# A change to a kernel

A Trainium2 kernel in raw Bass. Each change is traced through the code before it is run; then its result is given, and at the end why.

## The inputs

From the reference program:

~~~python
kernel_name = 'mk_xattn_ffn_d2_seqx_r8_d75ab4'
~~~

The reference program's inputs, by name, type and shape:

~~~text
x: float32 [4, 512, 128]
ctx_1024: float32 [4, 77, 128]
L0_xattn_Wq: float32 [128, 1024]
L0_xattn_Wk: float32 [128, 1024]
L0_xattn_Wv: float32 [128, 1024]
L0_xattn_Wo: float32 [1024, 128]
L0_ffn_Wq: float32 [512, 128]
L0_ffn_keys: float32 [4, 128, 2, 64]
L0_ffn_down_embed: float32 [2048, 128]
L0_ffn_up_embed: float32 [2048, 128]
L0_ffn_Wg: float32 [512, 128]
L0_ffn_Wu: float32 [512, 128]
L0_ffn_Wd: float32 [128, 512]
L1_xattn_fm_w: float32 [8, 8]
L1_xattn_fm_b: float32 [8]
L1_xattn_fc_w: float32 [128, 256]
L1_xattn_fc_b: float32 [128]
L1_ffn_gate_w: float32 [64, 128]
L1_ffn_gate_bias: float32 [64]
L1_ffn_We_gate: float32 [64, 128, 64]
L1_ffn_We_up: float32 [64, 128, 64]
L1_ffn_We_down: float32 [64, 64, 128]
L1_ffn_Ws_gate: float32 [128, 64]
L1_ffn_Ws_up: float32 [128, 64]
L1_ffn_Ws_down: float32 [64, 128]
~~~

## The kernel

This version passes the check below. Parts that the changes do not touch are left out, as marked.

~~~python
import concourse.bass as bass
from concourse import mybir
from contextlib import ExitStack
import numpy as np
F32 = mybir.dt.float32
F32R = mybir.dt.float32r
ALU = mybir.AluOpType
ACT = mybir.ActivationFunctionType
AX = mybir.AxisListType.X
P = 128
BATCH, SEQ, D = 4, 512, 128
TOKENS = BATCH * SEQ
TILES = TOKENS // P
PER_BATCH = SEQ // P
KEYS = 77
CTX = BATCH * KEYS
# ... lines 17 to 24 left out
ROWS = EXPERTS // SUBKEYS
E_CHUNKS = EXPERTS // P
INTER = 512
MOE_E, MOE_F = 64, 64
# ... lines 29 to 32 left out
class Memory:
    def __init__(self, nc, stack, name):
        self.nc, self.stack, self.name = nc, stack, name
    def sb(self, name, shape, dt=F32):
        return self.stack.enter_context(self.nc.sbuf_tensor(f"{self.name}_{name}", list(shape), dt))
    def bank(self, name):
        return self.stack.enter_context(self.nc.psum_tensor(f"{self.name}_{name}", [P, 512], F32))
    def sem(self, name):
        return self.stack.enter_context(self.nc.semaphore(f"{self.name}_{name}"))
class Chain:
    def __init__(self, eng, sem, base=0):
        self.eng, self.sem, self.base, self.n = eng, sem, base, 0
    def link(self, instruction):
        self.n += 1
# ... lines 47 to 56 stand in the diff
        self.stats_ready, self.moments_ready, self.sd_ready, self.rstd_ready, self.xn_ready, self.turned, self.kept = (
            m.sem(n) for n in ("stats_ready", "moments_ready", "sd_ready", "rstd_ready", "xn_ready", "xn_turned", "xn_kept"))
    def vector(self, dve):
        self.vector_moments(dve)
        for t in range(TILES):
# ... lines 62 to 71 stand in the diff
        if meanwhile:
            meanwhile()
        dve.wait_ge(self.sd_ready, 1)
        nc.vector.reciprocal(self.rstd[:, :], self.sd[:, :]).then_inc(self.rstd_ready, 1)
        dve.wait_ge(self.rstd_ready, 1)
    def vector_scale(self, t):
        scaled = self.nc.vector.tensor_scalar(self.xn[:, t, :], self.x[:, t, :], self.moments[:, t, 0:1], self.rstd[:, t:t + 1], ALU.subtract, ALU.mult)
        if t % 4 == 3:
            scaled.then_inc(self.xn_ready, 1)
    def scalar_deviation(self, act):
        act.wait_ge(self.moments_ready, 1)
# ... lines 83 to 101 stand in the diff
            norm.vector(dve)
        @block.scalar
        def _(act):
            norm.scalar_deviation(act)
            norm.scalar_keep(act)
# ... lines 107 to 113 stand in the diff
    turn_bank, out_bank = m.bank("turn"), m.bank("out")
    neg_top = m.sb("neg_top", [P, 2, HEADS])
    EXPS = 4
    exps = m.sb("exps", [P, EXPS, PADDED_KEYS])
    sums = m.sb("sums", [P, EXPS, HEADS])
    inverse = m.sb("inverse", [P, 2, HEADS])
    probsT = m.sb("probsT", [P, 2, KEY_CHUNKS, P])
    queries_ready = m.sem("queries_ready")
    CREDIT = 2
    AHEAD = 2
    scores_ready, neg_top_ready, exps_ready, inverse_ready, probs_ready = (
        m.sem(n) for n in ("scores_ready", "neg_top_ready", "exps_ready", "inverse_ready", "probs_ready"))
    ROUNDS = [range(4 * r, min(4 * r + 4, KEY_CHUNKS)) for r in range(3)]
    R = len(ROUNDS)
    turned, kept, out_ready, out_added, padded = (m.sem(n) for n in ("turned", "kept", "out_ready", "out_added", "padded"))
    block = stack.enter_context(nc.Block())
    def tile(b, k):
        return b + k // PER_BATCH, k % PER_BATCH, b * PER_BATCH + k
    def steps(eng, step):
        step(0, 0, True, False)
        with eng.Fori(0, BATCH - 1) as b:
            for k in range(1, PER_BATCH + 1):
                step(b, k, True, True)
        for k in range(1, PER_BATCH):
            step(BATCH - 1, k, k + AHEAD < PER_BATCH, True)
# ... lines 139 to 142 left out
    def _(pe):
        pe.sem_inc(turned, R * EXPS)
        pe.sem_inc(out_ready, CREDIT)
        pe.wait_ge(padded, 1)
        def scores(b, k):
# ... lines 148 to 151 left out
            for bank, col, cols, q, first in pieces:
                last = nc.tensor.matmul(scores_bank[k % 2][bank][:, col:col + cols], queries[:, q, P * j:P * j + P],
                                        keyT[:, bass.ds(batch * ALL_KEYS + first, cols)], start=True, stop=True)
            last.then_inc(scores_ready, 1)
        def turn(b, k, r):
# ... lines 157 to 159 left out
            pe.wait_ge(kept, n * R + (r + CREDIT))
            for i, c in enumerate(ROUNDS[r]):
                last = nc.tensor.transpose(turn_bank[:, P * i:P * i + P], exps[:, k % EXPS, P * c:P * c + P], ident[:, :])
            last.then_inc(turned, 1)
        def values(b, k, r):
            batch, j, n = tile(b, k)
            if r == 0:
                pe.wait_ge(kept, n * R + (R + CREDIT))
                pe.wait_ge(out_added, n + 1)
            for c in ROUNDS[r]:
                last = nc.tensor.matmul(out_bank[:, 0:D], probsT[:, k % 2, c, :], value[:, bass.ds((batch * KEY_CHUNKS + c) * D, D)],
# ... lines 171 to 183 left out
        for r in range(R):
            values(BATCH - 1, PER_BATCH - 1, r)
    @block.scalar
    def _(act):
        act.sem_inc(exps_ready, CREDIT)
        def fetch(batch):
            for q in range(CHUNKS):
                last = nc.scalar.activation(queries[:, q, :], source[:, q, bass.ds(batch * SEQ, SEQ)], ACT.Copy, scale=scale)
            last.then_inc(queries_ready, 1)
        def exponentials(b, k, more):
            batch, j, n = tile(b, k)
            act.wait_ge(neg_top_ready, n + 1)
            act.wait_ge(turned, n * R + R)
            for bank, (first, heads) in enumerate(BANK_HEADS):
                for i in range(heads):
                    h = first + i
                    last = nc.scalar.activation(exps[:, k % EXPS, KEYS * h:KEYS * h + KEYS],
                                                scores_bank[k % 2][bank][:, KEYS * i:KEYS * i + KEYS], ACT.Exp,
                                                bias=neg_top[:, k % 2, h:h + 1], accum_out=sums[:, k % EXPS, h:h + 1])
                if bank == 0 and j == PER_BATCH - AHEAD and more:
                    act.wait_ge(scores_ready, batch * PER_BATCH + PER_BATCH)
                    fetch(batch + 1)
            last.then_inc(exps_ready, 1)
        def step(b, k, ahead, before):
            exponentials(b, k, not (isinstance(b, int) and b == BATCH - 1))
# ... lines 209 to 211 left out
    def _(dve):
        dve.sem_inc(out_added, 1)
        dve.sem_inc(kept, CREDIT)
        def tops(b, k, banks=range(len(BANK_HEADS))):
            batch, j, n = tile(b, k)
            if 0 in banks:
                dve.wait_ge(scores_ready, n + 1)
            for bank in banks:
                first, heads = BANK_HEADS[bank]
                last = nc.vector.tensor_reduce(neg_top[:, k % 2, first:first + heads],
                                               scores_bank[k % 2][bank][:, 0:KEYS * heads].rearrange("p (h k) -> p h k", k=KEYS),
                                               AX, ALU.max, negate=True)
            if len(BANK_HEADS) - 1 in banks:
                last.then_inc(neg_top_ready, 1)
        def normalise(b, k):
# ... lines 227 to 231 left out
            nc.vector.tensor_tensor(e, e, inverse[:, k % 2, :].unsqueeze(2).broadcast_to([P, HEADS, KEYS]), ALU.mult).then_inc(probs_ready, 1)
        def keep(b, k, r):
            batch, j, n = tile(b, k)
            dve.wait_ge(turned, n * R + (r + 1 + R * EXPS))
            if r == 0:
                dve.wait_ge(out_ready, n + 1)
            chunks = len(ROUNDS[r])
            nc.vector.tensor_copy(probsT[:, k % 2, 4 * r:4 * r + chunks, :],
                                  turn_bank[:, 0:P * chunks].rearrange("p (c t) -> p c t", t=P)).then_inc(kept, 1)
        def add(b, k):
            batch, j, n = tile(b, k)
# ... lines 243 to 248 stand in the diff
                if ahead:
                    tops(b, k + AHEAD, [r])
            if not (isinstance(b, int) and b == BATCH - 1 and k == PER_BATCH - 1):
                normalise(b, k + 1)
            if before:
                add(b, k - 1)
        for k in range(AHEAD):
            tops(0, k)
        normalise(0, 0)
        steps(dve, step)
        add(BATCH - 1, PER_BATCH - 1)
class Early:
    SHAPES = dict(
        features=dict(fm=[P, 8], fb=[P, 1], fcT=[P, 2, D], by16=[P, 8], by8=[P, 16], sign=[P, 1], fcb=[P, D]),
        ffn=dict(wgT=[P, INTER], wuT=[P, INTER], wdT=[P, INTER // P, D], downT=[P, EXPERTS], up=[P, E_CHUNKS, D]),
        gating=dict(gate_w=[P, MOE_E], bias=[P, MOE_E], half_id=[P, MOE_E]))
    def __init__(self, m, io):
        self.io, self.tensors, self.loaded, self.needed = io, {}, {}, {}
        for stage, shapes in self.SHAPES.items():
            self.tensors[stage] = {name: m.sb(name, shape) for name, shape in shapes.items()}
            self.loaded[stage], self.needed[stage] = m.sem(f"{stage}_loaded"), 16 * len(shapes)
    def load(self, sp):
        for stage, tensors in self.tensors.items():
            for name, t in tensors.items():
# ... lines 273 to 282 stand in the diff
        kT, vT = m.sb("kT", [P, 8, CTX]), m.sb("vT", [P, 8, CTX])
        valueT = m.sb("valueT", [P, BATCH, PADDED_KEYS])
        banks = [m.bank(f"b{i}") for i in range(NB)]
        x_loaded, k_loaded, v_loaded, fold_loaded, ident_loaded, eps_ready, padded, zeroed = (
            m.sem(n) for n in ("x_loaded", "k_loaded", "v_loaded", "fold_loaded", "ident_loaded", "eps_ready", "padded", "zeroed"))
        proj, kv_kept, folded, keys_kept, values_kept, turned, turned_kept = (
            m.sem(n) for n in ("proj", "kv_kept", "folded", "keys_kept", "values_kept", "turned", "turned_kept"))
        TURNS = BATCH * KEY_CHUNKS // 4
        block = stack.enter_context(nc.Block())
        @block.sync
        def _(sp):
            sp.dma_start(wk[:, :], io["Wk"]).then_inc(k_loaded, 16)
            for w, name in ((wqT, "WqT"), (wo, "Wo")):
                for half in range(2):
                    rows = slice(64 * half, 64 * half + 64)
                    sp.dma_start(w[rows, half:HEADS:2, :], io[name][rows]).then_inc(fold_loaded, 16)
            sp.dma_start(x[:, :, :], io["x"]).then_inc(x_loaded, 16)
            sp.dma_start(ident[:, :], io["ident"]).then_inc(ident_loaded, 16)
            early.load(sp)
        @block.gpsimd
        def _(pool):
            nc.gpsimd.memset(eps[:, :], EPS).then_inc(eps_ready, 1)
            nc.gpsimd.memset(valueT[:, :, ALL_KEYS:PADDED_KEYS], 0.0).then_inc(padded, 1)
        @block.tensor
        def _(pe):
            for c in range(8):
                for i, w in enumerate((wk, wv)):
# ... lines 310 to 314 left out
                    nc.tensor.matmul(banks[n % NB][:, 0:CTX], w[:, P * c:P * c + P], ctxT[:, :], start=True, stop=True).then_inc(proj, 1)
            pe.wait_ge(fold_loaded, 64)
            pe.wait_ge(zeroed, 1)
            for h in range(HEADS):
                c = h // 2
                for i, (w, kv) in enumerate(((wqT, kT), (wo, vT))):
# ... lines 321 to 325 left out
                    nc.tensor.matmul(banks[n % NB][:, 0:CTX], w[:, h, :], kv[:, c, :], start=True, stop=True).then_inc(folded, 1)
            pe.wait_ge(ident_loaded, 16)
            norm.tensor(pe)
# ... lines 329 to 331 left out
            for t in range(TURNS):
                if t >= NB:
                    pe.wait_ge(turned_kept, t - NB + 1)
                for i in range(4):
                    b, c = (4 * t + i) // KEY_CHUNKS, (4 * t + i) % KEY_CHUNKS
                    last = nc.tensor.transpose(banks[t % NB][:, P * i:P * i + P], valueT[:, b, P * c:P * c + P], ident[:, :])
                last.then_inc(turned, 1)
        @block.scalar
        def _(act):
            act.dma_start(ctxT[:, :], io["ctxT"]).then_inc(k_loaded, 16)
            act.dma_start(wv[:, :], io["Wv"]).then_inc(v_loaded, 16)
            for n in range(16):
                act.wait_ge(proj, n + 1)
                nc.scalar.activation((kT, vT)[n % 2][:, n // 2, :], banks[n % NB][:, 0:CTX], ACT.Copy).then_inc(kv_kept, 1)
            act.wait_ge(eps_ready, 1)
            norm.scalar_deviation(act)
            keys = keyT[:, :].rearrange("p (b h k) -> p b h k", b=BATCH, h=HEADS)
            for n in range(0, 2 * HEADS, 2):
                act.wait_ge(folded, n + 1)
                nc.scalar.activation(keys[:, :, n // 2, :], banks[n % NB][:, 0:CTX].rearrange("p (b k) -> p b k", b=BATCH), ACT.Copy).then_inc(keys_kept, 1)
            norm.scalar_keep(act)
            keep_turned(nc, act, value, banks, turned, turned_kept, TURNS)
        @block.vector
        def _(dve):
# ... lines 356 to 359 left out
            dve.wait_ge(x_loaded, 16)
            norm.vector_moments(dve)
            values = valueT[:, :, 0:ALL_KEYS].rearrange("p b (h k) -> p b h k", h=HEADS)
            for n in range(1, 2 * HEADS, 2):
                dve.wait_ge(folded, n + 1)
                nc.vector.tensor_copy(values[:, :, n // 2, :], banks[n % NB][:, 0:CTX].rearrange("p (b k) -> p b k", b=BATCH)).then_inc(values_kept, 1)
                norm.vector_scale(n // 2)
def keep_turned(nc, act, value, banks, turned, turned_kept, turns):
# ... lines 368 to 389 stand in the diff
        minus_fm = m.sb("minus_fm", [P, 8])
        features = m.sb("features", [P, CH, CTX])
        valueT = m.sb("valueT", [P, BATCH, PADDED_KEYS])
        banks = [m.bank(f"b{i}") for i in range(NB)]
        loaded, sims_folded, sims_kept, minus_ready, spread_ready, z_ready, features_ready, keys_ready, folded, folded_kept, turned, turned_kept, padded = (
            m.sem(n) for n in ("loaded", "sims_folded", "sims_kept", "minus_ready", "spread_ready", "z_ready", "features_ready", "keys_ready", "folded",
                               "folded_kept", "turned", "turned_kept", "padded"))
        TURNS = BATCH * KEY_CHUNKS // 4
        half = 4 * KEYS
        block = stack.enter_context(nc.Block())
        @block.sync
        def _(sp):
            sp.dma_start(wq[:, :, :], io["ffn_wq"]).then_inc(loaded, 16)
            sp.dma_start(keysT[:, :, :], io["keysT"]).then_inc(loaded, 16)
# ... lines 404 to 407 left out
        def _(dve):
            def spread_out():
                nc.vector.tensor_scalar(minus_fm[:, :], fm[:, :], -1.0, None, ALU.mult).then_inc(minus_ready, 1)
                dve.wait_ge(minus_ready, 1)
                s4 = spread[:, :].rearrange("p (h s e) -> p h s e", h=HEADS, s=2)
                for s, w in enumerate((fm, minus_fm)):
                    nc.vector.tensor_tensor(s4[:, :, s, :], w[:, :].unsqueeze(1).broadcast_to([P, HEADS, 8]),
                                            by8[:, :].unsqueeze(2).broadcast_to([P, HEADS, 8]), ALU.mult)
                nc.vector.tensor_tensor(signed_bias[:, :], fb[:, :], sign[:, :], ALU.mult).then_inc(spread_ready, 1)
            early.wait(dve, "features")
            spread_out()
            def spread_keys():
                dve.wait_ge(features_ready, CH)
                k4 = keyT[:, :].rearrange("p (b h k) -> p b h k", b=BATCH, h=HEADS)
                f4 = features[:, :, :].rearrange("p c (b k) -> p c b k", b=BATCH)
                for b in range(BATCH):
                    for ch in range(CH):
                        last = nc.vector.tensor_tensor(k4[:, b, 8 * ch:8 * ch + 8, :],
                                                       f4[:, ch, b, :].unsqueeze(1).broadcast_to([P, 8, KEYS]),
                                                       by16[:, :].unsqueeze(2).broadcast_to([P, 8, KEYS]), ALU.mult)
                    last.then_inc(keys_ready, 1)
            norm.vector_moments(dve, spread_keys)
            for t in range(TILES):
                norm.vector_scale(t)
        @block.tensor
        def _(pe):
            early.wait(pe, "features")
            pe.wait_ge(spread_ready, 1)
            for ch in range(CH):
                nc.tensor.matmul(banks[ch][:, 0:CTX], spread[:, P * ch:P * ch + P], ctxT[:, :], start=True, stop=True).then_inc(z_ready, 1)
            pe.wait_ge(loaded, 32)
            for p in range(2):
                rows = slice(64 * p, 64 * p + 64)
                for h in range(SIM_HEADS):
                    last = nc.tensor.matmul(banks[2 + p][:, SUBKEYS * h:SUBKEYS * h + SUBKEYS], wq[rows, h, :], keysT[rows, h, :], start=True, stop=True)
                last.then_inc(sims_folded, 1)
            pe.wait_ge(sims_kept, 2)
            pe.wait_ge(features_ready, CH)
            for n in range(4 * BATCH):
# ... lines 447 to 450 left out
                nc.tensor.matmul(banks[n % NB][:, 0:half], fcT[:, i // 2, :], keyT[:, b * ALL_KEYS + half * i:b * ALL_KEYS + half * i + half],
                                 start=True, stop=True).then_inc(folded, 1)
            norm.tensor(pe)
            pe.wait_ge(folded_kept, 4 * BATCH)
            pe.wait_ge(padded, 1)
            for t in range(TURNS):
                if t >= NB:
                    pe.wait_ge(turned_kept, t - NB + 1)
                for i in range(4):
                    b, c = (4 * t + i) // KEY_CHUNKS, (4 * t + i) % KEY_CHUNKS
                    last = nc.tensor.transpose(banks[t % NB][:, P * i:P * i + P], valueT[:, b, P * c:P * c + P], ident[:, :])
                last.then_inc(turned, 1)
        @block.scalar
        def _(act):
            for ch in range(CH):
                act.wait_ge(z_ready, ch + 1)
                nc.scalar.activation(features[:, ch, :], banks[ch][:, 0:CTX], ACT.Exp, bias=signed_bias[:, 0:1]).then_inc(features_ready, 1)
            for p in range(2):
                act.wait_ge(sims_folded, p + 1)
                nc.scalar.activation(sim_w[:, p, :], banks[2 + p][:, :], ACT.Copy).then_inc(sims_kept, 1)
            norm.scalar_deviation(act)
            for n in range(4 * BATCH):
                act.wait_ge(folded, n + 1)
# ... lines 474 to 509 stand in the diff
        HALF = EXPERTS // 2
        HALF_ROWS, HALF_CHUNKS = ROWS // 2, E_CHUNKS // 2
        PAIR_T = 2 * P
        STREAMS = 3
        Y, X, TOPS = 0, SIM_HEADS * SUBKEYS, SIM_HEADS * (SUBKEYS + ROWS)
        WIDTH = TOPS + 2 * SIM_HEADS * TOPK
        tokens = m.sb("tokens", [P, 2, P])
        hidden = m.sb("hidden", [P, 2, INTER // P, PAIR_T])
# ... lines 518 to 527 left out
        kept = m.sb("kept", [P, 2, STREAMS, HALF])
        mixed = m.sb("mixed", [P, 2, HALF_CHUNKS, P])
        feed_bank = [m.bank(f"feed{i}") for i in range(3)]
        weight_bank = [[m.bank(f"weight{h}{i}") for i in range(2)] for h in range(2)]
        out_bank = m.bank("out")
        tokens_ready, sims_ready, shifted_ready, ex_ready, selected, diag_ready = (
            m.sem(n) for n in ("tokens_ready", "sims_ready", "shifted_ready", "ex_ready", "selected", "diag_ready"))
        FEEDS, SILUS = 12, 10
        feed_ready, silu_ready, hidden_ready = (m.sem(n) for n in ("feed_ready", "silu_ready", "hidden_ready"))
        prod_ready, prod_used, kept_ready, weight_ready, mixed_ready = (
            m.sem(n) for n in ("prod_ready", "prod_used", "kept_ready", "weight_ready", "mixed_ready"))
        out_ready, out_added, best_ready, own_ready, select_chain, keep_chain = (
            m.sem(n) for n in ("out_ready", "out_added", "best_ready", "own_ready", "select_chain", "keep_chain"))
        T = PER_BATCH
# ... lines 542 to 547 left out
        block = stack.enter_context(nc.Block())
        @block.tensor
        def _(pe):
            def sims(q, k):
                n = q * T + k
# ... lines 553 to 558 left out
                for bank in range(2):
                    last = nc.tensor.matmul(feed_bank[bank][:, :], tokens[:, k % 2, :], sim_w[:, bank, :], start=True, stop=True)
                last.then_inc(sims_ready, 1)
            def feed(q, i, steps=range(FEEDS)):
                pair = q * 2 + i
                group = xnT[:, bass.ds(pair * PAIR_T, PAIR_T)]
# ... lines 565 to 589 left out
            def mix_out(q, k, half):
                n = q * T + k
                if half == 0:
                    pe.wait_ge(out_added, n + 1)
# ... lines 594 to 616 left out
            early.wait(pe, "ffn")
# ... lines 618 to 628 left out
        def _(act):
            def fetch(q, k):
# ... lines 631 to 633 left out
                nc.scalar.activation(tokens[:, k % 2, :], xnT[:, bass.ds(n * P, P)], ACT.Copy).then_inc(tokens_ready, 1)
            def exponentials(q, k):
                n = q * T + k
                act.wait_ge(shifted_ready, n + 1)
                if k >= 2:
                    act.wait_ge(selected, n - 1)
                nc.scalar.activation(ex[:, k % 2, :], shifted[:, k % 2, :], ACT.Exp).then_inc(ex_ready, 1)
            def silus(q, i):
                pair = q * 2 + i
                for s in range(SILUS):
                    act.wait_ge(feed_ready, pair * FEEDS + (s + 1))
                    if s == 0 and not (isinstance(pair, int) and pair == 0):
                        act.wait_ge(out_added, pair * 2 - 1)
                    if s == 2:
                        act.wait_ge(mixed_ready, pair * 4 + (MIXED_CREDIT - 4))
                    bank = feed_bank[s % 3][:, :].rearrange("p (c t) -> p c t", t=PAIR_T)
                    dst = hidden[:, i % 2, 2 * s:2 * s + 2, :] if s < 2 else act_w[:, i % 2, 2 * (s - 2):2 * (s - 2) + 2, :]
                    nc.scalar.activation(dst, bank, ACT.Silu).then_inc(silu_ready, 1)
            def products(q, k):
                n = q * T + k
                act.wait_ge(ex_ready, n + 1)
                for half in range(2):
                    for h in range(MADE[half]):
                        act.wait_ge(prod_used, n * UNITS + (MADE[0] * half + (1, 3, 2, 4)[h]))
                        for a in range(HALF_ROWS):
                            row = X + ROWS * h + HALF_ROWS * half + a
                            last = nc.scalar.activation(prod[:, half, h, SUBKEYS * a:SUBKEYS * a + SUBKEYS],
                                                        ex[:, k % 2, Y + SUBKEYS * h:Y + SUBKEYS * h + SUBKEYS], ACT.Copy,
                                                        scale=ex[:, k % 2, row:row + 1])
                        last.then_inc(prod_ready, 1)
# ... lines 664 to 681 left out
        def _(pool):
            def diagonals(q, k):
# ... lines 684 to 690 left out
                nc.gpsimd.tensor_tensor(diag[:, k % 2, 1:STREAMS, :], ident[:, :].unsqueeze(1).broadcast_to([P, 2, P]),
                                        r[:, 2:4].unsqueeze(2).broadcast_to([P, 2, P]), ALU.mult).then_inc(diag_ready, 1)
# ... lines 693 to 700 left out
        def _(dve):
# ... lines 702 to 743 left out
            def keep_picked(q, k, half):
# ... lines 745 to 755 left out
                if own:
                    h, shape = SIM_HEADS - 1, [P, HALF_ROWS, SUBKEYS]
                    rows = X + ROWS * h + HALF_ROWS * half
                    tt(prod[:, half, h, :].rearrange("p (a k) -> p a k", k=SUBKEYS), ex[:, k % 2, rows:rows + HALF_ROWS].unsqueeze(2).broadcast_to(shape),
                       ex[:, k % 2, Y + SUBKEYS * h:Y + SUBKEYS * h + SUBKEYS].unsqueeze(1).broadcast_to(shape), ALU.mult).then_inc(own_ready, 1)
                both = kept[:, half, 0, :]
                threshold(both, 0).then_inc(prod_used, 1)
                threshold(prod[:, half, 1, :], 1).then_inc(keep_chain, 1)
                threshold(kept[:, half, 1, :], 2).then_inc(prod_used, 1)
# ... lines 765 to 769 left out
                last = threshold(kept[:, half, 2, :], 3)
# ... lines 771 to 781 left out
                nc.vector.scalar_tensor_tensor(unclipped_w[:, :, :], unclipped[:, :, :], -1.0, inverse[:, :].unsqueeze(1).broadcast_to([P, 2, SIM_HEADS]),
                                               op0=ALU.mult, op1=ALU.mult, accum_out=minus_sum[:, :]).then_inc(keep_chain, 1)
                dve.wait_ge(keep_chain, chain.base + (2 + extra))
                nc.vector.tensor_scalar(clip_add[:, :], minus_sum[:, :], float(SIM_HEADS), total[:, 0:1], ALU.add, ALU.mult).then_inc(keep_chain, 1)
                dve.wait_ge(keep_chain, chain.base + (3 + extra))
                tt(both[:, HALF - 1:HALF], both[:, HALF - 1:HALF], clip_add[:, :], ALU.add).then_inc(kept_ready, 1)
            def mix(q, k, half):
                n = q * T + k
# ... lines 790 to 797 left out
            def join(q, i):
                pair = q * 2 + i
                for s in range(2):
                    dve.wait_ge(feed_ready, pair * FEEDS + (SILUS + s + 1))
                    gates = hidden[:, i % 2, 2 * s:2 * s + 2, :]
                    tt(gates, gates,
                       feed_bank[(SILUS + s) % 3][:, :].rearrange("p (c t) -> p c t", t=PAIR_T), ALU.mult).then_inc(hidden_ready, 1)
            def add(q, k):
                n = q * T + k
# ... lines 807 to 812 stand in the diff
                if ahead and k % 2:
                    join(q, (k + 1) // 2)
                if before:
                    mix(q, k - 1, 1)
                keep_picked(q, k, 1)
                if ahead:
                    tops(q, k + 2)
# ... lines 820 to 825 stand in the diff
            dve.sem_inc(prod_used, UNITS)
            tops(0, 0)
            join(0, 0)
            tops(0, 1)
            step(0, 0, before=False)
            with dve.Fori(0, TILES // T - 1) as q:
                for k in range(1, T + 1):
                    step(q, k)
            for k in range(1, T):
# ... lines 835 to 840 stand in the diff
        combT = mk.sb("combT", [P, TOKENS], F32R)
        gate_w, bias, half_id = (early.tensors["gating"][n] for n in ("gate_w", "bias", "half_id"))
        m = Memory(nc, keep, "f1g")
        wide = [P, TILES, MOE_E]
        score, biased, masked, sel = (m.sb(n, wide) for n in ("score", "biased", "masked", "sel"))
        hi_lo = m.sb("hi_lo", [P, TILES, 2, MOE_E], F32R)
        tour = [m.sb(f"tour{i}", [P, TILES, GROUPS, 4]) for i in range(6)]
        group_score, group_top, mask = (m.sb(n, [P, TILES, GROUPS]) for n in ("group_score", "group_top", "mask"))
        picked = m.sb("picked", [P, TILES, 8])
        total, inverse = m.sb("total", [P, TILES]), m.sb("inverse", [P, TILES])
        chain, logits_ready, score_ready, comb_ready, gates_turned, comb_kept = (m.sem(n) for n in ("chain", "logits_ready", "score_ready", "comb_ready", "gates_turned", "comb_kept"))
        def gate_tensor(pe, logit_bank, turn_bank):
            early.wait(pe, "gating")
            for t in range(TILES):
                i = nc.tensor.matmul(logit_bank[t // 8][:, MOE_E * (t % 8):MOE_E * (t % 8) + MOE_E], xnT[:, P * t:P * t + P], gate_w[:, :], start=True, stop=True)
            i.then_inc(logits_ready, 1)
            pe.wait_ge(comb_ready, 1)
            for t in range(TILES):
                i = nc.tensor.transpose(turn_bank[t // 4][:, P * (t % 4):P * (t % 4) + P],
                                        hi_lo[:, t, :, :].rearrange("p s e -> p (s e)").bitcast(F32), ident[:, :])
            i.then_inc(gates_turned, 1)
        def gate_scalar(act, logit_bank, turn_bank):
# ... lines 863 to 867 left out
            for i in range(4):
                last = nc.scalar.activation(combT[:, 512 * i:512 * i + 512], turn_bank[i][:, :], ACT.Copy)
            last.then_inc(comb_kept, 1)
        def gate_vector(dve):
            k = Chain(dve, chain)
            tt, ts = nc.vector.tensor_tensor, nc.vector.tensor_scalar
            early.wait(dve, "gating")
            dve.wait_ge(score_ready, 1)
            k.link(tt(biased[:, :, :], score[:, :, :], bias[:, :].unsqueeze(1).broadcast_to(wide), ALU.add))
# ... lines 877 to 889 left out
            k.link(tt(group_score[:, :, :].rearrange("p t g -> p (t g)").unsqueeze(2), best[:, :, 0:1], next_[:, :, 0:1], ALU.add))
            for t in range(TILES):
                last = nc.vector.max(group_top[:, t, :], group_score[:, t, :])
            k.link(last)
            k.link(tt(mask[:, :, :], group_score[:, :, :], group_top[:, :, TOP_GROUPS - 1:TOP_GROUPS].broadcast_to([P, TILES, GROUPS]), ALU.is_ge))
            k.link(ts(mask[:, :, :], mask[:, :, :], 1.0, BIG, ALU.subtract, ALU.mult))
            k.link(tt(masked[:, :, :].rearrange("p t (g e) -> p (t g) e", e=GROUP_E), b3,
                      mask[:, :, :].rearrange("p t g -> p (t g)").unsqueeze(2).broadcast_to([P, TILES * GROUPS, GROUP_E]), ALU.add))
            for t in range(TILES):
# ... lines 899 to 909 left out
        with ExitStack() as stack:
# ... lines 911 to 919 left out
            one, one_ready = m.sb("one", [P, 1]), m.sem("one_ready")
            w_hi, w_lo = m.sb("w_hi", [P, 2, W], F32R), m.sb("w_lo", [P, 2, W], F32R)
            spread = m.sb("spread", [P, 2, 2, MOE_F], F32R)
# ... lines 923 to 928 left out
            raw_loaded = [m.sem(f"raw{i}_loaded") for i in range(2)]
            tok_hi_ready, tok_lo_ready, w_hi_ready, w_ready = (m.sem(n) for n in ("tok_hi_ready", "tok_lo_ready", "w_hi_ready", "w_ready"))
            g_ready, u_ready, c_ready, silu_ready, gu_ready, hid_ready, hi_ready, lo_ready, hid_used = (
                m.sem(n) for n in ("g_ready", "u_ready", "c_ready", "silu_ready", "gu_ready", "hid_ready", "hi_ready", "lo_ready", "hid_used"))
            y_ready, y_kept, turned, x_ready, stored = (m.sem(n) for n in ("y_ready", "y_kept", "turned", "x_ready", "stored"))
# ... lines 934 to 957 left out
            def _(pool):
# ... lines 959 to 968 left out
                with pool.Fori(0, LOOPS) as i:
                    for s in range(2):
# ... lines 971 to 974 left out
                        nc.gpsimd.tensor_copy(spread[:, slot, :, :], half_id[:, bass.ds((i * 2 + s) * 2, 2)].unsqueeze(2).broadcast_to([P, 2, MOE_F])).then_inc(w_ready, 1)
            @block.tensor
            def _(pe):
# ... lines 978 to 1030 left out
                for g in range(NG):
# ... lines 1032 to 1037 left out
                    last.then_inc(turned, 1)
            @block.scalar
            def _(act):
# ... lines 1041 to 1045 left out
                def high(base, n, first=False):
# ... lines 1047 to 1049 left out
                    nc.scalar.activation(hid_hi[:, n % RING, :], hid[:, n % 2, :], ACT.Copy).then_inc(hi_ready, 1)
                def token_split():
                    for i in range(NG):
                        last = nc.scalar.activation(tok_hi[:, 512 * i:512 * i + 512], xnT[:, 512 * i:512 * i + 512], ACT.Copy)
# ... lines 1054 to 1069 left out
                for g in range(NG):
                    act.wait_ge(y_ready, g + 1)
                    nc.scalar.activation(yT[:, 512 * g:512 * g + 512], y_bank[g][:, :], ACT.Copy).then_inc(y_kept, 1)
            @block.vector
            def _(dve):
# ... lines 1075 to 1087 left out
                def token_split():
                    dve.wait_ge(tok_hi_ready, 1)
                    nc.vector.tensor_tensor(tok_lo[:, :], xnT[:, :], tok_hi[:, :].bitcast(F32), ALU.subtract).then_inc(tok_lo_ready, 1)
# ... lines 1091 to 1103 left out
                gate_vector(dve)
                steps(dve, first_step, step, last_step)
                for g in range(NG):
                    dve.wait_ge(turned, g + 1)
                    nc.vector.tensor_copy(x[:, 4 * g:4 * g + 4, :], t_bank[:, :].rearrange("p (t d) -> p t d", t=4)).then_inc(x_ready, 1)
def program(nc, io, out, stop=9):
    with ExitStack() as stack:
        m = Memory(nc, stack, "main")
        x = m.sb("x", [P, TILES, D])
# ... lines 1113 to 1134 stand in the diff
                stored = Memory(nc, s, "st").sem("stored")
                block = s.enter_context(nc.Block())
                @block.sync
                def _(sp):
                    sp.dma_start(out, x[:, :, :]).then_inc(stored, 16)
                    sp.wait_ge(stored, 16)
def kernel(**inputs):
    import numpy as np
    import concourse.bacc as bacc
# ... lines 1144 to 1146 left out
    pairs = np.concatenate([
        a["L1_ffn_We_gate"].reshape(PAIRS, 2, D, MOE_F).transpose(2, 0, 1, 3).reshape(D, PAIRS, P),
        a["L1_ffn_We_up"].reshape(PAIRS, 2, D, MOE_F).transpose(2, 0, 1, 3).reshape(D, PAIRS, P),
        a["L1_ffn_We_down"].reshape(PAIRS, P, D).transpose(1, 0, 2)], axis=2)
# ... lines 1151 to 1153 left out
    shared[0:MOE_F, 2 * P:2 * P + D] = a["L1_ffn_Ws_down"]
    laid = {
        "x": a["x"].reshape(TILES, P, D).transpose(1, 0, 2),
        "ctxT": a["ctx_1024"].reshape(CTX, D).T,
        "WqT": a["L0_xattn_Wq"].T.reshape(8, P, D).transpose(1, 0, 2),
        "Wk": a["L0_xattn_Wk"],
        "Wv": a["L0_xattn_Wv"],
        "Wo": a["L0_xattn_Wo"].reshape(8, P, D).transpose(1, 0, 2),
        "ffn_wq": a["L0_ffn_Wq"].reshape(2, SIM_HEADS, 64, D).transpose(0, 2, 1, 3).reshape(P, SIM_HEADS, D),
        "keysT": a["L0_ffn_keys"].transpose(2, 3, 0, 1).reshape(P, SIM_HEADS, SUBKEYS),
        "downT": a["L0_ffn_down_embed"].T,
        "up": a["L0_ffn_up_embed"].reshape(E_CHUNKS, P, D).transpose(1, 0, 2),
        "wgT": a["L0_ffn_Wg"].T,
        "wuT": a["L0_ffn_Wu"].T,
        "wdT": a["L0_ffn_Wd"].T.reshape(INTER // P, P, D).transpose(1, 0, 2),
        "fm": np.tile(a["L1_xattn_fm_w"].T, (16, 1)),
        "fb": np.tile(a["L1_xattn_fm_b"], 16).reshape(P, 1),
        "fcT": a["L1_xattn_fc_w"].T.reshape(2, P, D).transpose(1, 0, 2),
        "fcb": np.tile(a["L1_xattn_fc_b"], (P, 1)),
        "gate_w": a["L1_ffn_gate_w"].T,
        "bias": np.tile(a["L1_ffn_gate_bias"], (P, 1)),
        "pairs": pairs.reshape(D, PAIRS * 3 * P),
        "shared": shared,
        "ident": np.eye(P, dtype=np.float32),
# ... lines 1178 to 1184 left out
    io = {k: nc.dram_tensor(f"in_{k}", v.shape, F32, kind="ExternalInput").ap() for k, v in laid.items()}
    out = nc.dram_tensor("out_x", (P, TILES, D), F32, kind="ExternalOutput").ap()
    program(nc, io, out)
    r = run(nc, [{f"in_{k}": v for k, v in laid.items()}], core_ids=[0])
    got = r.results[0]["out_x"]
    return np.ascontiguousarray(got.transpose(1, 0, 2)).reshape(BATCH, SEQ, D)
~~~

## The check

Each version is built for the chip and then run in the instruction-level simulator with its race detector on. The run must end, and the outputs must be finite and agree with the reference within bounds. A version can fail by a data race, a semaphore race, a deadlock, NaN or inf, wrong values, a read of memory that it has not written, or a refusal by the build. The simulator fills memory that was never written with NaN and refuses most reads of bytes that still belong to an earlier tile.

## Change 1, to the kernel above

~~~diff
--- before.py
+++ after.py
@@ -47,10 +47,9 @@
         instruction.then_inc(self.sem, 1)
         self.eng.wait_ge(self.sem, self.base + self.n)
 class Norm:
-    def __init__(self, nc, m, x, xnT, ident, eps):
-        self.nc, self.x, self.xnT, self.ident, self.eps = nc, x, xnT, ident, eps
+    def __init__(self, nc, m, x, xnT, ident, eps, stats, stats_made=True):
+        self.nc, self.x, self.xnT, self.ident, self.eps, self.stats, self.stats_made = nc, x, xnT, ident, eps, stats, stats_made
         self.xn = m.sb("xn", [P, TILES, D])
-        self.stats = m.sb("stats", [P, TILES, 6])
         self.moments = m.sb("moments", [P, TILES, 2])
         self.sd, self.rstd = m.sb("sd", [P, TILES]), m.sb("rstd", [P, TILES])
         self.banks = [m.bank(f"xn_turned{i}") for i in range(2)]
@@ -62,10 +61,11 @@
             self.vector_scale(t)
     def vector_moments(self, dve, meanwhile=None):
         nc = self.nc
-        for t in range(TILES):
-            last = nc.vector.bn_stats(self.stats[:, t, :], self.x[:, t, :])
-        last.then_inc(self.stats_ready, 1)
-        dve.wait_ge(self.stats_ready, 1)
+        if not self.stats_made:
+            for t in range(TILES):
+                last = nc.vector.bn_stats(self.stats[:, t, :], self.x[:, t, :])
+            last.then_inc(self.stats_ready, 1)
+            dve.wait_ge(self.stats_ready, 1)
         for t in range(TILES):
             last = nc.vector.bn_aggr(self.moments[:, t, :], self.stats[:, t, :])
         last.then_inc(self.moments_ready, 1)
@@ -83,19 +83,23 @@
         self.nc.scalar.activation(self.sd[:, :], self.moments[:, :, 1], ACT.Sqrt, bias=self.eps[:, 0:1]).then_inc(self.sd_ready, 1)
     def tensor(self, pe):
         for g in range(4):
-            pe.wait_ge(self.xn_ready, g + 1)
-            if g >= 2:
-                pe.wait_ge(self.kept, g - 1)
-            for i in range(4):
-                last = self.nc.tensor.transpose(self.banks[g % 2][:, P * i:P * i + P], self.xn[:, 4 * g + i, :], self.ident[:, :])
-            last.then_inc(self.turned, 1)
+            self.tensor_group(pe, g)
+    def tensor_group(self, pe, g):
+        pe.wait_ge(self.xn_ready, g + 1)
+        if g >= 2:
+            pe.wait_ge(self.kept, g - 1)
+        for i in range(4):
+            last = self.nc.tensor.transpose(self.banks[g % 2][:, P * i:P * i + P], self.xn[:, 4 * g + i, :], self.ident[:, :])
+        last.then_inc(self.turned, 1)
     def scalar_keep(self, act):
         for g in range(4):
-            act.wait_ge(self.turned, g + 1)
-            self.nc.scalar.activation(self.xnT[:, 512 * g:512 * g + 512], self.banks[g % 2][:, :], ACT.Copy).then_inc(self.kept, 1)
-def layer_norm(nc, name, x, xnT, ident, eps):
+            self.scalar_keep_group(act, g)
+    def scalar_keep_group(self, act, g):
+        act.wait_ge(self.turned, g + 1)
+        self.nc.scalar.activation(self.xnT[:, 512 * g:512 * g + 512], self.banks[g % 2][:, :], ACT.Copy).then_inc(self.kept, 1)
+def layer_norm(nc, name, x, xnT, ident, eps, stats):
     with ExitStack() as stack:
-        norm = Norm(nc, Memory(nc, stack, name), x, xnT, ident, eps)
+        norm = Norm(nc, Memory(nc, stack, name), x, xnT, ident, eps, stats)
         block = stack.enter_context(nc.Block())
         @block.vector
         def _(dve):
@@ -107,7 +111,7 @@
         @block.tensor
         def _(pe):
             norm.tensor(pe)
-def attention(nc, m, stack, x, source, ident, keyT, value, scale, pieces):
+def attention(nc, m, stack, x, stats, source, ident, keyT, value, scale, pieces):
     CHUNKS = source.shape[1]
     queries = m.sb("queries", [P, CHUNKS, SEQ])
     scores_bank = [[m.bank(f"scores{s}{i}") for i in range(3)] for s in range(2)]
@@ -243,6 +247,8 @@
             dve.wait_ge(out_ready, n + 1 + CREDIT)
             row = x[:, bass.ds(n, 1), :].rearrange("p o d -> p (o d)")
             nc.vector.tensor_tensor(row, row, out_bank[:, 0:D], ALU.add).then_inc(out_added, 1)
+            dve.wait_ge(out_added, n + 2)
+            nc.vector.bn_stats(stats[:, bass.ds(n, 1), :].rearrange("p o s -> p (o s)"), row)
         def step(b, k, ahead, before):
             for r in range(R):
                 keep(b, k, r)
@@ -273,10 +279,10 @@
                 sp.dma_start(t[:], self.io[name]).then_inc(self.loaded[stage], 16)
     def wait(self, eng, stage):
         eng.wait_ge(self.loaded[stage], self.needed[stage])
-def dense_setup(nc, mk, io, x, xnT, ident, eps, ctxT, keyT, value, early):
+def dense_setup(nc, mk, io, x, stats, xnT, ident, eps, ctxT, keyT, value, early):
     with ExitStack() as stack:
         m = Memory(nc, stack, "a0s")
-        norm = Norm(nc, m, x, xnT, ident, eps)
+        norm = Norm(nc, m, x, xnT, ident, eps, stats, stats_made=False)
         NB = 6
         wqT, wo = m.sb("wqT", [P, HEADS, D]), m.sb("wo", [P, HEADS, D])
         wk, wv = m.sb("wk", [P, 1024]), m.sb("wv", [P, 1024])
@@ -368,22 +374,22 @@
     for t in range(turns):
         act.wait_ge(turned, t + 1)
         nc.scalar.activation(value[:, 4 * D * t:4 * D * t + 4 * D], banks[t % len(banks)][:, :], ACT.Copy).then_inc(turned_kept, 1)
-def dense_attention(nc, io, x, xnT, ident, eps, ctxT, early):
+def dense_attention(nc, io, x, stats, xnT, ident, eps, ctxT, early):
     with ExitStack() as keep:
         mk = Memory(nc, keep, "a0")
         keyT = mk.sb("keyT", [P, BATCH * ALL_KEYS])
         value = mk.sb("value", [P, BATCH * KEY_CHUNKS * D])
-        dense_setup(nc, mk, io, x, xnT, ident, eps, ctxT, keyT, value, early)
+        dense_setup(nc, mk, io, x, stats, xnT, ident, eps, ctxT, keyT, value, early)
         with ExitStack() as stack:
             m = Memory(nc, stack, "a0t")
             pieces = [(bank, 0, KEYS * heads, 0, KEYS * first) for bank, (first, heads) in enumerate(BANK_HEADS)]
-            attention(nc, m, stack, x, xnT[:, :].unsqueeze(1), ident, keyT, value, 64 ** -0.5, pieces)
+            attention(nc, m, stack, x, stats, xnT[:, :].unsqueeze(1), ident, keyT, value, 64 ** -0.5, pieces)
 FEATURE_CHUNKS = 2
-def feature_setup(nc, io, x, xnT, ident, eps, ctxT, keyT, value, spread, signed_bias, early, sim_w):
+def feature_setup(nc, io, x, stats, xnT, ident, eps, ctxT, keyT, value, spread, signed_bias, early, sim_w):
     CH = FEATURE_CHUNKS
     with ExitStack() as stack:
         m = Memory(nc, stack, "a1s")
-        norm = Norm(nc, m, x, xnT, ident, eps)
+        norm = Norm(nc, m, x, xnT, ident, eps, stats)
         NB = 6
         fm, fb, fcT, by16, by8, sign = (early.tensors["features"][n] for n in ("fm", "fb", "fcT", "by16", "by8", "sign"))
         wq, keysT = m.sb("wq", [P, SIM_HEADS, D]), m.sb("keysT", [P, SIM_HEADS, SUBKEYS])
@@ -474,36 +480,56 @@
                 nc.scalar.activation(valueT[:, n // 4, half * (n % 4):half * (n % 4) + half], banks[n % NB][:, 0:half], ACT.Copy).then_inc(folded_kept, 1)
             norm.scalar_keep(act)
             keep_turned(nc, act, value, banks, turned, turned_kept, TURNS)
-def feature_attention(nc, x, xnT, ident, keyT, value, spread, signed_bias, early):
+def feature_attention(nc, x, stats, xnT, ident, eps, keyT, value, spread, signed_bias, early):
     CH = FEATURE_CHUNKS
     with ExitStack() as keep:
         mk = Memory(nc, keep, "a1")
         features = mk.sb("features", [P, CH, TOKENS])
         with ExitStack() as stack:
             m = Memory(nc, stack, "a1q")
+            norm = Norm(nc, m, x, xnT, ident, eps, stats)
             fcb = early.tensors["features"]["fcb"]
-            banks = [m.bank(f"z{i}") for i in range(8)]
-            z_ready = m.sem("z_ready")
+            banks = [m.bank(f"z{i}") for i in range(4)]
+            z_ready, features_ready = m.sem("z_ready"), m.sem("features_ready")
             block = stack.enter_context(nc.Block())
             @block.vector
             def _(dve):
+                norm.vector(dve)
                 early.wait(dve, "features")
+                dve.wait_ge(norm.xn_ready, 4)
                 nc.vector.tensor_tensor(x[:, :, :], x[:, :, :], fcb[:, :].unsqueeze(1).broadcast_to([P, TILES, D]), ALU.add)
             @block.tensor
             def _(pe):
-                for n in range(8):
-                    nc.tensor.matmul(banks[n][:, :], spread[:, P * (n % CH):P * (n % CH) + P], xnT[:, SEQ * (n // CH):SEQ * (n // CH) + SEQ],
-                                     start=True, stop=True).then_inc(z_ready, 1)
+                def products(g):
+                    pe.wait_ge(norm.kept, g + 1)
+                    if g >= 2:
+                        pe.wait_ge(features_ready, CH * (g - 1))
+                    for ch in range(CH):
+                        nc.tensor.matmul(banks[2 * (g % 2) + ch][:, :], spread[:, P * ch:P * ch + P], xnT[:, SEQ * g:SEQ * g + SEQ],
+                                         start=True, stop=True).then_inc(z_ready, 1)
+                for g in range(BATCH):
+                    norm.tensor_group(pe, g)
+                    if g:
+                        products(g - 1)
+                products(BATCH - 1)
             @block.scalar
             def _(act):
-                for n in range(8):
-                    act.wait_ge(z_ready, n + 1)
-                    nc.scalar.activation(features[:, n % CH, SEQ * (n // CH):SEQ * (n // CH) + SEQ], banks[n][:, :], ACT.Exp, bias=signed_bias[:, 0:1])
+                def exponentials(g):
+                    for ch in range(CH):
+                        act.wait_ge(z_ready, CH * g + ch + 1)
+                        nc.scalar.activation(features[:, ch, SEQ * g:SEQ * g + SEQ], banks[2 * (g % 2) + ch][:, :], ACT.Exp,
+                                             bias=signed_bias[:, 0:1]).then_inc(features_ready, 1)
+                norm.scalar_deviation(act)
+                for g in range(BATCH):
+                    norm.scalar_keep_group(act, g)
+                    if g:
+                        exponentials(g - 1)
+                exponentials(BATCH - 1)
         with ExitStack() as stack:
             m = Memory(nc, stack, "a1t")
             pieces = [(0, 0, 6 * KEYS, 0, 0), (1, 0, 2 * KEYS, 0, 6 * KEYS), (1, 2 * KEYS, 3 * KEYS, 1, 8 * KEYS), (2, 0, 5 * KEYS, 1, 11 * KEYS)]
-            attention(nc, m, stack, x, features[:, :, :], ident, keyT, value, float(D) ** -0.5, pieces)
-def product_key_ffn(nc, x, xnT, ident, early, sim_w):
+            attention(nc, m, stack, x, stats, features[:, :, :], ident, keyT, value, float(D) ** -0.5, pieces)
+def product_key_ffn(nc, x, stats, xnT, ident, early, sim_w):
     wgT, wuT, wdT, downT, up = (early.tensors["ffn"][n] for n in ("wgT", "wuT", "wdT", "downT", "up"))
     with ExitStack() as stack:
         m = Memory(nc, stack, "f0t")
@@ -807,6 +833,10 @@
                 dve.wait_ge(out_ready, n + 1)
                 row = x[:, bass.ds(n, 1), :].rearrange("p o d -> p (o d)")
                 tt(row, row, out_bank[:, 0:D], ALU.add).then_inc(out_added, 1)
+            def statistics(q, k):
+                n = q * T + k
+                dve.wait_ge(out_added, n + 2)
+                nc.vector.bn_stats(stats[:, bass.ds(n, 1), :].rearrange("p o s -> p (o s)"), x[:, bass.ds(n, 1), :].rearrange("p o d -> p (o d)"))
             def step(q, k, before=True, ahead=True):
                 select(q, k)
                 keep_picked(q, k, 0)
@@ -820,6 +850,8 @@
                 if before:
                     add(q, k - 1)
                 mix(q, k, 0)
+                if before:
+                    statistics(q, k - 1)
             dve.sem_inc(mixed_ready, MIXED_CREDIT)
             dve.sem_inc(hidden_ready, 1)
             dve.sem_inc(out_added, 1)
@@ -835,6 +867,7 @@
                 step(TILES // T - 1, k, ahead=k < T - 2)
             mix(TILES // T - 1, T - 1, 1)
             add(TILES // T - 1, T - 1)
+            statistics(TILES // T - 1, T - 1)
 def expert_ffn(nc, io, x, xnT, ident, out, early):
     with ExitStack() as keep:
         mk = Memory(nc, keep, "f1")
@@ -1113,22 +1146,22 @@
         xnT = m.sb("xnT", [P, TOKENS])
         ctxT = m.sb("ctxT", [P, CTX])
         ident = m.sb("ident", [P, P])
+        stats = m.sb("stats", [P, TILES, 6])
         eps = m.sb("eps", [P, 1])
         early = Early(Memory(nc, stack, "early"), io)
         sim_w = m.sb("sim_w", [P, 2, SIM_HEADS * SUBKEYS])
-        dense_attention(nc, io, x, xnT, ident, eps, ctxT, early)
+        dense_attention(nc, io, x, stats, xnT, ident, eps, ctxT, early)
         with ExitStack() as layer1:
             m1 = Memory(nc, layer1, "layer1")
             keyT, value = m1.sb("keyT", [P, BATCH * ALL_KEYS]), m1.sb("value", [P, BATCH * KEY_CHUNKS * D])
             spread, signed_bias = m1.sb("spread", [P, FEATURE_CHUNKS * P]), m1.sb("signed_bias", [P, 1])
             if stop > 1:
-                feature_setup(nc, io, x, xnT, ident, eps, ctxT, keyT, value, spread, signed_bias, early, sim_w)
-                product_key_ffn(nc, x, xnT, ident, early, sim_w)
+                feature_setup(nc, io, x, stats, xnT, ident, eps, ctxT, keyT, value, spread, signed_bias, early, sim_w)
+                product_key_ffn(nc, x, stats, xnT, ident, early, sim_w)
             if stop > 2:
-                layer_norm(nc, "ln2", x, xnT, ident, eps)
-                feature_attention(nc, x, xnT, ident, keyT, value, spread, signed_bias, early)
+                feature_attention(nc, x, stats, xnT, ident, eps, keyT, value, spread, signed_bias, early)
         if stop > 3:
-            layer_norm(nc, "ln3", x, xnT, ident, eps)
+            layer_norm(nc, "ln3", x, xnT, ident, eps, stats)
             expert_ffn(nc, io, x, xnT, ident, out, early)
         else:
             with ExitStack() as s:
~~~

### Trace

1. Hunks in order.
   - `Norm` takes `stats` from outside, plus a `stats_made` flag. The `bn_stats` loop and the `stats_ready` pair run only when the flag is False.
   - `tensor` and `scalar_keep` are split into per-group methods. `layer_norm` passes `stats`.
   - `attention`'s `add` gains a wait on `out_added` and a `bn_stats` into `stats[:, n, :]`.
   - `dense_setup` uses `stats_made=False`. `feature_setup` uses the default.
   - `feature_attention` builds a `Norm` inside its block and has 4 z banks instead of 8. It adds `features_ready`, interleaves groups and gates the `fcb` add.
   - `product_key_ffn` gains `statistics`, called in `step` and at the tail.
   - `program` allocates `stats` [P,16,6], drops the `ln2` call and passes the new arguments.

2. Arguments. `feature_attention(nc, x, stats, xnT, ident, eps, keyT, value, spread, signed_bias, early)` matches its call position by position. So do `dense_attention`, `dense_setup`, `feature_setup`, `product_key_ffn` and both `attention` calls. `layer_norm(nc, "ln3", x, xnT, ident, eps, stats)` matches too. The printed parts of `product_key_ffn` contain no other `stats`; its left-out lines cannot be checked.

3. Who writes `stats` before each read?
   - dense_setup: `if not self.stats_made` runs 16 `bn_stats`, with the increment on the last, `dve.wait_ge(self.stats_ready, 1)`, then `bn_aggr`. This is unchanged in order.
   - feature_setup: reads what attention 0 wrote.
   - feature_attention: reads what the product-key FFN wrote.
   - ln3: reads what attention 1 wrote.
   
   Each such read needs all 16 tiles, taken after the last change of x. The loops decide that.

4. Attention loop coverage. `step(0,0,..,False)` adds nothing. Fori b=0..2 with k=1..4 calls `add(b, k-1)`, giving n=0..3, 4..7 and 8..11. The static tail, b=3 with k=1..3, gives n=12,13,14, and the final `add(BATCH - 1, PER_BATCH - 1)` gives 15. All 16 rows get statistics once.

5. Is the same-engine read of `row` ordered after its write? The skill page on VectorE says the DRAIN does not make such a read safe, so a semaphore is needed. `dve.sem_inc(out_added, 1)` starts the count at 1. Add n=0 brings it to 2 and the wait asks n+2 = 2. For n=7 the count becomes 9 and the wait asks 9; for n=15 both are 17. The only printed incrementers are DVE's own, so the value is reached exactly by this add and not by an earlier one. PE's `out_added >= n+1` keeps its meaning. The wait depends on nothing but an already issued DVE instruction, so it cannot hang.

6. Operands of the new `bn_stats`. The output `stats[:, bass.ds(n, 1), :]` flattened is [P,6] fp32 and the input is [P,128] fp32, both in SBUF. The dynamic slice and rearrange have the same form as `row`, which is already accepted for `tensor_tensor`, and the 6-wide output is the one the old static call used. The start steps by 24 bytes, which is 4-byte aligned.

7. FFN `statistics`. In the middle, `step(q,k)` does `add(q, k-1)`, `mix(q,k,0)`, then `statistics(q, k-1)` with n=q*4+k-1. `dve.sem_inc(out_added, 1)` is also printed here, so the count is n+2 after add n. Could another add intervene between the two? Only `mix` does, and it cannot make a wait already met fail. Tiles are q=0..2 with k=1..4 → 0..11, q=3 with k=1..3 → 12..14, and the tail → 15. No DVE write to row n follows its add in the printed code. `mix`'s body is partly left out, but its role does not touch the stats buffer in any printed line.

8. Last `bn_stats` against the next block's `bn_aggr`: no increment is attached. Does the end of a `Block` order it? The old feature code issued `activation(features...)` with no increment, and the next block's `queries` fetch consumed it. The old `fcb` `tensor_tensor` likewise had no increment before attention's adds on the same engine. Such accesses crossed the block boundary under the race detector, so completion at the boundary is shown by the printed code. The old stats of each stage are read by `bn_aggr` in one block and overwritten in a later one, which the same boundary covers.

9. `feature_attention`, PE order, with the `kept`/features waits:
   - tg0, tg1, products0 (kept≥1)
   - tg2 (xn_ready≥3, kept≥1), products1 (kept≥2)
   - tg3 (kept≥2), products2 (kept≥3, features_ready≥2)
   - products3 (kept≥4, features_ready≥4)
   
   ACT order: deviation, keep0, keep1, exp0 (z 1,2), keep2, exp1 (3,4), keep3, exp2, exp3.
   
   Is there a cycle? keep1 needs tg1, which precedes products0. exp0 needs products0, which needs keep0. keep2 needs tg2, issued after products0. products2 needs exp0, which comes before keep2. products3 needs exp1, which comes before keep3. Every edge points backward, so no cycle forms.

10. PSUM reuse in that block. products2 writes z banks 0 and 1, and `features_ready >= CH*(2-1)=2` means both exponentials of group 0 completed. products3 writes banks 2 and 3 after count 4. Turn bank 0 is rewritten by tg2 after keep0, and bank 1 by tg3 after keep1. z banks and turn banks are distinct, 4+2=6 of 8. Each matmul has 512 fp32 columns, one bank, with `start=True`.

11. The `fcb` add rewrites all of x in place while `vector_scale` reads it. `xn_ready` rises at t=3,7,11,15, and `dve.wait_ge(norm.xn_ready, 4)` waits for the t=15 scale; VectorE is strict FIFO, so earlier reads have finished. Nothing else reads x here, since the `bn_stats` loop is skipped. The normalised x is still the one before `fcb`, as when `ln2` ran first. Attention 1 then takes statistics of rows that already include `fcb`, as ln3 requires.

12. Removed wait: with `stats_made` True, `stats_ready` is neither incremented nor awaited. `moments_ready` → sd → `rstd_ready` still orders moments before the scaling.

13. Space. `stats` is 16*6*4 = 384 bytes, now live throughout. `a1q` gains `xn` at 8 KiB, but `a1t` allocates `exps` and `probsT` beside the same `features`, which is larger. The FFN total cannot be formed from the printed lines; its growth is 384 bytes.

14. Weighing. No fault was met. The riskiest new access is the `bn_stats` of a row just added, closed by `dve.wait_ge(out_added, n + 2)` in both loops. The remaining doubt is the unseen FFN lines and the 384 bytes of growth there. The forecast is that the check is passed.

Verdict before the run: it passes the check (chance of passing: 88 in 100).

### Result

The version passed the check.

## Why change 1 passed

A near version failed with a data race:

~~~text
RaceCondition: Single-core race (core 0)
WRITE(main_x) without proper synchronization with prior op READ(main_x) which is DVE instruction #996, but this WRITE is only synchronized with DVE instructions through #995.
Prior Instruction I-4403 : DVE TensorScalarPtr wait:S[a1q_rstd_ready]>=1 out=[dt.float32@a1q_xn_set:[[2048, 128], [1, 128]]] in=[dt.float32@main_x_set:[[2048, 128], [1, 128]], dt.float32@a1q_moments_set:[[32, 128], [1, 1]], dt.float32@a1q_rstd_set:[[16, 128], [1, 1]]] op0=AluOpType.subtract reverse0=False op1=AluOpType.mult reverse1=False apply_transpose=False is_tensor_scalar_addr=False is_scalar_tensor_tensor=False is_tensor_tensor_scan=False negate_second_output=False 
[cut]
~~~

From that version to this one:

~~~diff
--- before.py
+++ after.py
@@ -497,4 +497,5 @@
                 norm.vector(dve)
                 early.wait(dve, "features")
+                dve.wait_ge(norm.xn_ready, 4)
                 nc.vector.tensor_tensor(x[:, :, :], x[:, :, :], fcb[:, :].unsqueeze(1).broadcast_to([P, TILES, D]), ALU.add)
             @block.tensor
~~~

The place that could most easily break is the in-place `fcb` add in `feature_attention`. The normalisation now runs in the same block. `norm.vector(dve)` issues sixteen scales that read `x`, and the next compute instruction rewrites all of `x`.

In the near version the only wait between them was `early.wait(dve, "features")`, which covers input loads and not the scales. The message names a WRITE of `main_x` against a READ by DVE instruction #996, a TensorScalarPtr that writes `a1q_xn` and carries the `a1q_rstd_ready` wait. Its operands and that wait fit the scale of t=0. The write was synchronised only through #995.

The passing version adds `dve.wait_ge(norm.xn_ready, 4)`. `vector_scale` increments `xn_ready` at t=3, 7, 11 and 15, so a count of 4 means the last scale is complete, and with it the in-order scales before it.

The deciding rule comes from the message: the checker wants proper synchronization, such as a wait or an explicit drain, even between a DVE read and a later DVE write of the same bytes. The VectorE page measures only a missing wait before a read after a write, so harm on a chip from the near version is not settled. In the kernel before the change, the scales sat in the separate `layer_norm` block and the end of that block protected them.

The new `bn_stats` reads are held by `dve.wait_ge(out_added, n + 2)`, since the count starts at 1 and reaches n+2 with add n.

The trace in hindsight. The forecast was right. Step 11 decided it: it names the in-place add, the sixteen reads before it and the wait that the near version lacked. Recounted: `out_added` is 2, 9 and 17 after adds 0, 7 and 15; six of eight PSUM banks are in use; `stats` takes 384 bytes per partition. Step 14 ranked the `bn_stats` wait as the riskiest access, while the near run failed at the `fcb` add. Step 7 leaned partly on the left-out body of `mix`, and step 13 on an FFN space total that cannot be formed; the pass settles both for this build and simulator. Step 8 inferred ordering at a block's end from earlier code, and the pass agrees.

To carry over. When a normalisation is merged into a block that later rewrites its input in place, check that a wait on the completion of the last reader, or on the same engine an explicit drain, stands before the write, even when both run on the Vector engine.
